# A change to a kernel

A Trainium2 kernel in Tile for eight cores. Each change is traced through the code before it is run; then its result is given, and at the end why.

## The inputs

From the reference program:

~~~python
kernel_name = 'mk_recurrent_d1_jaxref_r4_cca3bb'
~~~

The reference program's inputs, by name, type and shape, before any split over the cores:

~~~text
L0_attn_x: bfloat16 [4, 512, 512]
L0_attn_W_Q: bfloat16 [16, 512, 128]
L0_attn_W_K: bfloat16 [16, 512, 128]
L0_attn_W_V: bfloat16 [16, 512, 128]
L0_attn_W_O: bfloat16 [16, 128, 512]
L0_attn_b_Q: bfloat16 [16, 128]
L0_attn_b_K: bfloat16 [16, 128]
L0_attn_b_V: bfloat16 [16, 128]
L0_attn_b_O: bfloat16 [512]
L0_ffn_gate_w: bfloat16 [1408, 512]
L0_ffn_up_w: bfloat16 [1408, 512]
L0_ffn_down_w: bfloat16 [512, 1408]
L0_ffn_gate_s: bfloat16 [1408]
L0_ffn_up_s: bfloat16 [1408]
L0_ffn_down_s: bfloat16 [512]
~~~

## The kernel

This version passes the check below.

~~~python
import math
import concourse.bass as bass
import concourse.libnrt as libnrt
from concourse import mybir
from concourse.masks import make_identity
from concourse.replica_groups import get_dma_mask_from_physical
AF = mybir.ActivationFunctionType
ALU = mybir.AluOpType
AX = mybir.AxisListType
ET = mybir.EngineType
BF = mybir.dt.bfloat16
F32 = mybir.dt.float32
ALL = ("core_a", "core_b", "hbm")
NH = 8
NI = 176
NC_I = 11
SC = 1.0 / math.sqrt(128.0)
LO, HI = 1e-25, 1e20
def input_shard_spec():
    return {
        "L0_attn_x": (("core_a", "core_b"), None, None),
        "L0_attn_W_Q": ("hbm", None, None),
        "L0_attn_W_K": ("hbm", None, None),
        "L0_attn_W_V": ("hbm", None, None),
        "L0_attn_W_O": ("hbm", None, None),
        "L0_attn_b_Q": ("hbm", None),
        "L0_attn_b_K": ("hbm", None),
        "L0_attn_b_V": ("hbm", None),
        "L0_ffn_gate_w": (ALL, None),
        "L0_ffn_up_w": (ALL, None),
        "L0_ffn_down_w": (ALL, None),
        "L0_ffn_gate_s": (ALL,),
        "L0_ffn_up_s": (ALL,),
        "L0_ffn_down_s": (ALL,),
    }
def _target(arm, r):
    node = arm.pa.node_id
    lg = arm.logical - arm.logical % 8 + r
    pa = libnrt.PhysicalAddress.from_phys(libnrt.logical_to_physical_core_id(lg, node), node)
    return pa, get_dma_mask_from_physical(arm.pa.phys, pa.phys)
def _nbits(m):
    return bin(m).count("1")
def kernel(tc, ins, outs):
    nc = tc.nc
    I = {k[3:]: v for k, v in ins.items()}
    out = outs[0]
    x = I["attn_x"]
    with tc.sbuf_pool(name="const", bufs=1) as cp, tc.sbuf_pool(name="work", bufs=3) as wp, \
            tc.psum_pool(name="ps", bufs=2) as pp:
        x_sb = cp.tile([128, 4, 512], BF, name="x_sb")
        xm = cp.tile([128, 2, 512], BF, name="xm")
        vec = cp.tile([16, 128], BF, name="vec")
        gw = cp.tile([88, 2, 512], BF, name="gw")
        uw = cp.tile([88, 2, 512], BF, name="uw")
        raw = cp.tile([128, 2, 4, 176], BF, name="raw")
        gub = cp.tile([128, 2, 176], BF, name="gub")
        dw = cp.tile([64, 1408], BF, name="dw")
        fsc = cp.tile([64, 1], BF, name="fsc")
        fsf = cp.tile([64, 1], F32, name="fsf")
        WQ = cp.tile([128, NH, 512], BF, name="WQ")
        WK = cp.tile([128, NH, 512], BF, name="WK")
        WV = cp.tile([128, NH, 512], BF, name="WV")
        WO = cp.tile([128, NH, 512], BF, name="WO")
        bO = cp.tile([128, 512], BF, name="bO")
        mine = cp.tile([128, 2112], BF, name="mine")
        every = cp.tile([128, 8, 2112], BF, name="every")
        xn = cp.tile([128, 4, 512], BF, name="xn")
        xnT = cp.tile([128, 4, 512], BF, name="xnT")
        xnTm = cp.tile([128, 4, 256], BF, name="xnTm")
        bVb = cp.tile([128, NH, 128], BF, name="bVb")
        acc = cp.tile([128, 4, 512], F32, name="acc")
        sp = cp.tile([128, 4, 512], BF, name="sp")
        srecv = cp.tile([128, 2, 512], BF, name="srecv")
        stot = cp.tile([128, 2, 512], BF, name="stot")
        yg = cp.tile([128, 2, 512], BF, name="yg")
        gr = cp.tile([128, 8, 2, 512], BF, name="gr")
        for t, eng in ((0, nc.sync), (3, nc.scalar), (1, nc.sync), (2, nc.sync)):
            eng.dma_start(out=x_sb[:, t, :], in_=x[0, 128 * t:128 * t + 128, :])
        for w, wname in ((gw, "ffn_gate_w"), (uw, "ffn_up_w")):
            nc.sync.dma_start(out=w[:], in_=I[wname].rearrange("(a p) d -> p a d", a=2))
        def wload(dst, name, lo, hi):
            nc.sync.dma_start(out=dst[:, lo:hi, :],
                              in_=I[name][lo:hi].rearrange("h (p c) e -> p h (c e)", p=128))
        for lo, hi in ((0, 1), (1, 2), (2, 4), (4, 6), (6, 7), (7, 8)):
            wload(WQ, "attn_W_Q", lo, hi)
            wload(WK, "attn_W_K", lo, hi)
            wload(WV, "attn_W_V", lo, hi)
            if lo == 0:
                for k, bname in enumerate(("attn_b_Q", "attn_b_K")):
                    nc.sync.dma_start(out=vec[8 * k:8 * k + 8, :], in_=I[bname][:, :])
                nc.sync.dma_start(out=bVb[:], in_=I["attn_b_V"].rearrange("(o h) e -> o h e", o=1).broadcast_to([128, NH, 128]))
                for k, sname in enumerate(("ffn_gate_s", "ffn_up_s")):
                    nc.sync.dma_start(out=gub[:, k, :],
                                      in_=I[sname].rearrange("(o i) -> o i", o=1).broadcast_to([128, 176]))
            if lo == 1:
                nc.sync.dma_start(out=dw[:], in_=I["ffn_down_w"][:, :])
            nc.sync.dma_start(out=WO[:, lo:hi, :], in_=I["attn_W_O"][lo:hi].rearrange("h e d -> e h d"))
        nc.sync.dma_start(out=bO[:], in_=I["attn_b_O"].rearrange("(o d) -> o d", o=1).broadcast_to([128, 512]))
        warm = cp.tile([128, 128], BF, name="warm")
        nc.vector.memset(warm[:], 0.0)
        tiny = cp.tile([128, 1], F32, name="tiny")
        nc.vector.memset(tiny[:], 1.0)
        mhalf = cp.tile([128, 1], F32, name="mhalf")
        nc.vector.memset(mhalf[:], -0.5)
        ident = cp.tile([128, 128], BF, name="ident")
        mv = cp.tile([128, 4, 2], F32, name="mv")
        rstd = cp.tile([128, 4], F32, name="rstd")
        ve = cp.tile([128, 4], F32, name="ve")
        nmean = cp.tile([128, 1], F32, name="nmean")
        bcol = cp.tile([128, 16], F32, name="bcol")
        stt = [cp.tile([128, 6], F32, name=f"st{t}") for t in range(3)]
        scr = cp.tile([128, 512], BF, name="scr")
        etiny = cp.tile([128, 2], F32, name="etiny")
        def warmup(n):
            pwm = pp.tile([128, 128], F32, name="z", bufs=1)
            for _ in range(n):
                nc.tensor.matmul(pwm[:], warm[:], warm[:], start=True, stop=True)
        def bn(t):
            nc.vector.bn_stats(stt[t][:], x_sb[:, t, :])
        def aggr(t):
            nc.vector.bn_aggr(mv[:, t, :], stt[t][:])
        def rsq(t):
            eng = nc.gpsimd if t in (1, 3) else nc.vector
            eng.tensor_scalar(out=ve[:, t:t + 1], in0=mv[:, t, 1:2], scalar1=1e-5, scalar2=None, op0=ALU.add)
            nc.gpsimd.tensor_tensor(out=rstd[:, t:t + 1], in0=ve[:, t:t + 1], in1=mhalf[:], op=ALU.pow)
        def apply(t):
            nc.vector.tensor_scalar(out=xn[:, t, :], in0=x_sb[:, t, :], scalar1=mv[:, t, 0:1],
                                    scalar2=rstd[:, t:t + 1], op0=ALU.subtract, op1=ALU.mult)
        def act_mean(t):
            nc.scalar.activation(scr[:], x_sb[:, t, :], AF.Copy, scale=1.0 / 512, accum_out=mv[:, t, 0:1])
            nc.scalar.mul(nmean[:], mv[:, t, 0:1], -1.0 / math.sqrt(512.0))
        def act_var(t):
            nc.scalar.activation(scr[:], x_sb[:, t, :], AF.Square, bias=nmean[:], scale=1.0 / math.sqrt(512.0),
                                 accum_out=mv[:, t, 1:2])
        pxs = {}
        def xtr(t):
            px = pxs[t] = (pp.tile([128, 4, 128], BF, name="pt") if t in (0, 3) else
                           pp.tile([128, 4, 128], BF, name="z", bufs=1))
            xv = xn[:, t, :].rearrange("p (d c) -> p d c", c=4)
            for c in range(4):
                nc.tensor.transpose(px[:, c, :], xv[:, :, c], ident[:])
        def xev(t, eng):
            (nc.vector.tensor_copy if eng == "v" else nc.scalar.copy)(out=xnT[:, :, 128 * t:128 * t + 128], in_=pxs[t][:])
        p0 = {}
        def proj0(t):
            lo, hi = 128 * t, 128 * t + 128
            for nm, W in (("q", WQ), ("k", WK), ("v", WV)):
                if nm not in p0:
                    p0[nm] = pp.tile([128, 512], F32, name="s", bufs=3)
                for c in range(4):
                    w, xx = W[:, 0, 128 * c:128 * c + 128], xnT[:, c, lo:hi]
                    if nm == "v":
                        w, xx = xx, w
                    nc.tensor.matmul(p0[nm][:, lo:hi], w, xx, start=c == 0, stop=c == 3)
        pgu = [pp.tile([128, 4, 256], BF, name="pj") for _ in range(2)]
        def gu_tr(k, a):
            wv = (gw, uw)[k][:, a, :].rearrange("p (d c) -> p d c", c=4)
            for c in range(4):
                nc.tensor.transpose(pgu[k][:, c, 88 * a:88 * a + 88], wv[:, :, c], ident[0:88, 0:88])
        def gu_ev(k):
            nc.scalar.copy(out=raw[:, k, :, :], in_=pgu[k][:, :, 0:176])
        def gu_scale(k):
            nc.gpsimd.tensor_tensor(out=mine[:, 704 * k:704 * k + 704].rearrange("p (c i) -> p c i", c=4),
                                    in0=raw[:, k, :, :], in1=gub[:, k, :].unsqueeze(1).broadcast_to([128, 4, 176]),
                                    op=ALU.mult)
        with tc.manual_schedule(engines={ET.PE, ET.DVE, ET.Activation, ET.Pool}):
            nc.scalar.activation(etiny[:, 0:1], tiny[:], AF.Exp)
            make_identity(nc, ident[:])
            cap = cp.tile([128, 128], BF, name="cap")
            nc.gpsimd.memset(cap[:], 3e38)
            nc.gpsimd.affine_select(out=cap[:], in_=cap[:], pattern=[[1, 128]], compare_op=ALU.is_ge, fill=0.0,
                                    base=0, channel_multiplier=-1)
            warmup(36)
            act_mean(3)
            bn(0)
            aggr(0)
            rsq(0)
            bn(1)
            aggr(1)
            rsq(1)
            apply(0)
            act_var(3)
            rsq(3)
            gu_tr(0, 0)
            xtr(0)
            bn(2)
            xev(0, "a")
            gu_tr(0, 1)
            gu_tr(1, 0)
            gu_tr(1, 1)
            apply(1)
            aggr(2)
            rsq(2)
            mask = cp.tile([128, 512], BF, name="mask")
            nc.gpsimd.memset(mask[:], 0.0)
            nc.gpsimd.affine_select(out=mask[:, 384:512], in_=mask[:, 384:512], pattern=[[-1, 128]],
                                    compare_op=ALU.is_ge, fill=1e30, base=0, channel_multiplier=1)
            pid_p = nc.gpsimd.partition_id()
            half_p = pid_p % 2
            nc.gpsimd.dma_start(out=fsc[:], in_=I["ffn_down_s"].rearrange("(p a) -> p a", a=1))
            nc.gpsimd.dma_start(out=xm[:], in_=x[0, bass.ds(half_p * 256, 256), :].rearrange("(t p) d -> p t d", p=128))
            xtr(1)
            proj0(0)
            xev(1, "a")
            apply(3)
            xtr(3)
            proj0(1)
            xev(3, "a")
            gu_ev(0)
            gu_ev(1)
            apply(2)
            xtr(2)
            pv = pp.tile([128, 16], BF, name="pt")
            nc.tensor.transpose(pv[:], vec[:], ident[0:16, 0:16])
            xev(2, "v")
            proj0(3)
            nc.vector.tensor_scalar(out=bcol[:, 0:8], in0=pv[:, 0:8], scalar1=SC, scalar2=None, op0=ALU.mult)
            nc.vector.tensor_copy(out=bcol[:, 8:16], in_=pv[:, 8:16])
            proj0(2)
        def ffn_scale():
            gu_scale(0)
            gu_scale(1)
            nc.gpsimd.tensor_copy(out=fsf[:], in_=fsc[:])
            dv = dw[:].rearrange("p (r i) -> p r i", r=8)
            for lo, hi, i0, i1 in ((0, 1024, 0, 128), (1024, 1408, 128, 176)):
                nc.gpsimd.tensor_scalar(out=ds_[:, lo:hi].rearrange("p (r i) -> p r i", r=8), in0=dv[:, :, i0:i1],
                                        scalar1=fsf[:], scalar2=None, op0=ALU.mult)
        def ffn_down():
            pw = pp.tile([128, NC_I, 64], BF, name="pt")
            for c in range(NC_I):
                nc.tensor.transpose(pw[:, c, :], ds_[:, 128 * c:128 * c + 128], ident[0:64, 0:64])
            nc.scalar.copy(out=mine[:, 1408:2112].rearrange("p (c h) -> p c h", c=NC_I), in_=pw[:])
        ds_ = cp.tile([64, 1408], BF, name="ds_")
        ffn_scale()
        with tc.collective(replica_groups=[list(range(8))], shared_outs=[every[:], srecv[:], gr[:]], sems=5) as cc:
            sW, sS, sA, sB, sC = cc.sems
            ev = every
            left = cp.tile([128, 2, 4, 384], BF, name="left")
            ones = cp.tile([128, 1], BF, name="ones")
            nc.gpsimd.memset(ones[:], 1.0)
            ri = cp.tile([128, 4 * NH], F32, name="ri")
            TOFF = (0, 512, 896, 1152)
            st_ = {h: {} for h in range(NH)}
            def proj_q(h):
                pq = pp.tile([128, 512], F32, name="pj")
                for c in range(4):
                    nc.tensor.matmul(pq[:], WQ[:, h, 128 * c:128 * c + 128], xnT[:, c, :], start=c == 0, stop=c == 3)
                return pq
            def evac_q(h, pq):
                QT = wp.tile([128, 512], BF, name="QT")
                nc.scalar.activation(QT[:], pq[:], AF.Identity, bias=bcol[:, h:h + 1], scale=SC)
                st_[h]["QT"] = QT
            def proj_k(h):
                pk = pp.tile([128, 512], F32, name="pj")
                for c in range(4):
                    nc.tensor.matmul(pk[:], WK[:, h, 128 * c:128 * c + 128], xnT[:, c, :], start=c == 0, stop=c == 3)
                evac_k(h, pk)
            def evac_k(h, pk):
                KT = wp.tile([128, 512], BF, name="KT")
                nc.scalar.activation(KT[:], pk[:], AF.Identity, bias=bcol[:, 8 + h:9 + h])
                st_[h]["KT"] = KT
            def proj_v(h):
                pvv = pp.tile([128, 4, 128], F32, name="pj")
                for t in range(4):
                    for c in range(4):
                        nc.tensor.matmul(pvv[:, t, :], xnT[:, c, 128 * t:128 * t + 128],
                                         WV[:, h, 128 * c:128 * c + 128], start=c == 0, stop=c == 3)
                evac_v(h, pvv[:])
            def evac_v(h, pvv):
                V = st_[h]["V"] = wp.tile([128, 4, 128], BF, name="V")
                nc.vector.tensor_tensor(out=V[:], in0=pvv, in1=bVb[:, h, :].unsqueeze(1).broadcast_to([128, 4, 128]), op=ALU.add)
            def scores(h, js):
                d = st_[h]
                if "PT" not in d:
                    d["PT"] = wp.tile([128, 1280], BF, name="PT", bufs=2)
                PT = d["PT"]
                o0, o1 = TOFF[js[0]], TOFF[js[-1]] + 512 - 128 * js[-1]
                ps = pp.tile([128, 512], F32, name="s", bufs=3)
                for j in js:
                    n = 512 - 128 * j
                    o = TOFF[j] - o0
                    nc.tensor.matmul(ps[:, o:o + n], d["KT"][:, 128 * j:128 * j + 128], d["QT"][:, 128 * j:512],
                                     start=True, stop=True)
                nc.scalar.activation(PT[:, o0:o1], ps[:, 0:o1 - o0], AF.Exp)
                for j in js:
                    nc.vector.tensor_tensor(out=PT[:, TOFF[j]:TOFF[j] + 128], in0=PT[:, TOFF[j]:TOFF[j] + 128],
                                            in1=cap[:], op=ALU.min)
            def sums(h, eng=nc.gpsimd):
                PT = st_[h]["PT"]
                sm = st_[h]["sm"] = wp.tile([128, 384], BF, name="sm", bufs=2)
                eng.tensor_tensor(out=sm[:], in0=PT[:, 128:512], in1=PT[:, 512:896], op=ALU.add)
                eng.tensor_tensor(out=sm[:, 128:384], in0=sm[:, 128:384], in1=PT[:, 896:1152], op=ALU.add)
                eng.tensor_tensor(out=sm[:, 256:384], in0=sm[:, 256:384], in1=PT[:, 1152:1280], op=ALU.add)
            def rowsum(h):
                pr = pp.tile([128, 4], F32, name="pt")
                for i in range(4):
                    if "sm" not in st_[h]:
                        for j in range(i + 1):
                            o = TOFF[j] + 128 * (i - j)
                            nc.tensor.matmul(pr[:, i:i + 1], st_[h]["PT"][:, o:o + 128], ones[:], start=j == 0, stop=j == i)
                        continue
                    src = st_[h]["sm"][:, 128 * i - 128:128 * i] if i else st_[h]["PT"][:, 0:128]
                    nc.tensor.matmul(pr[:, i:i + 1], src, ones[:], start=True, stop=True)
                nc.vector.reciprocal(ri[:, 4 * h:4 * h + 4], pr[:])
            def pvmm(h):
                d = st_[h]
                pz = pp.tile([128, 512], F32, name="z", bufs=1)
                for j in range(4):
                    n = 512 - 128 * j
                    nc.tensor.matmul(pz[:, 128 * j:512], d["V"][:, j, :], d["PT"][:, TOFF[j]:TOFF[j] + n],
                                     start=j == 0, stop=j == 3)
                d["zT"] = wp.tile([128, 512], BF, name="zT", bufs=2)
                nc.scalar.copy(out=d["zT"][:], in_=pz[:])
            def w_o(h, ts, r=None, tag="pt", aside=False):
                for t in ts:
                    pw = pp.tile([128, 512], F32, name=tag, bufs=None if tag == "pt" else 1)
                    nc.tensor.matmul(pw[:], st_[h]["zT"][:, 128 * t:128 * t + 128], WO[:, h, :], start=True, stop=True)
                    dst = (sp if h == NH - 1 else acc)[:, t, :]
                    sc = 1.0 if r is None else r[:, 4 * h + t:4 * h + t + 1]
                    if aside:
                        tmp = wp.tile([128, 512], F32, name="tmp", bufs=2)
                        nc.scalar.activation(tmp[:], pw[:], AF.Copy, scale=sc)
                        nc.gpsimd.tensor_tensor(out=dst, in0=tmp[:], in1=acc[:, t, :], op=ALU.add)
                    elif h == 0:
                        nc.vector.tensor_scalar(out=dst, in0=pw[:], scalar1=sc, scalar2=None, op0=ALU.mult)
                    else:
                        nc.vector.scalar_tensor_tensor(out=dst, in0=pw[:], scalar=sc, in1=acc[:, t, :], op0=ALU.mult, op1=ALU.add)
            def safe_attention():
                POFF = (0, 128, 384, 768)
                QT, KT, P, PT, V, zT = (cp.tile(sh, BF, name="safe_" + nm) for nm, sh in (
                    ("QT", [128, 512]), ("KT", [128, 512]), ("P", [128, 1280]), ("PT", [128, 1280]),
                    ("V", [128, 4, 128]), ("zT", [128, 512])))
                mn, rs, rc = (cp.tile([128, 4], F32, name="safe_" + nm) for nm in ("mn", "rs", "rc"))
                nc.vector.memset(acc[:], 0.0)
                with tc.For_i(0, NH, 1) as h:
                    wq, wk, wv, wo, bv = (w[:, bass.ds(h, 1), :].rearrange("p o e -> p (o e)") for w in (WQ, WK, WV, WO, bVb))
                    bq, bk = bcol[:, bass.ds(h, 1)], bcol[:, bass.ds(h + 8, 1)]
                    for dst, w, bias, sc in ((QT, wq, bq, SC), (KT, wk, bk, 1.0)):
                        pq = pp.tile([128, 512], F32, name="pj")
                        for c in range(4):
                            nc.tensor.matmul(pq[:], w[:, 128 * c:128 * c + 128], xnT[:, c, :], start=c == 0, stop=c == 3)
                        nc.scalar.activation(dst[:], pq[:], AF.Identity, bias=bias, scale=sc)
                    pvv = pp.tile([128, 4, 128], F32, name="pj")
                    for t in range(4):
                        for c in range(4):
                            nc.tensor.matmul(pvv[:, t, :], xnT[:, c, 128 * t:128 * t + 128], wv[:, 128 * c:128 * c + 128],
                                             start=c == 0, stop=c == 3)
                    nc.vector.tensor_tensor(out=V[:], in0=pvv[:], in1=bv.unsqueeze(1).broadcast_to([128, 4, 128]), op=ALU.add)
                    for i in range(4):
                        n = 128 * (i + 1)
                        ps = pp.tile([128, 512], F32, name="s", bufs=3)
                        nc.tensor.matmul(ps[:, :n], QT[:, 128 * i:128 * i + 128], KT[:, :n], start=True, stop=True)
                        nc.vector.scalar_tensor_tensor(out=ps[:, :n], in0=ps[:, :n], scalar=-1.0, in1=mask[:, 512 - n:512],
                                                       op0=ALU.mult, op1=ALU.add)
                        nc.vector.tensor_reduce(out=mn[:, i:i + 1], in_=ps[:, :n], op=ALU.min, axis=AX.X)
                        nc.scalar.activation(P[:, POFF[i]:POFF[i] + n], ps[:, :n], AF.Exp, bias=mn[:, i:i + 1], scale=-1.0,
                                             accum_out=rs[:, i:i + 1])
                    nc.vector.reciprocal(rc[:], rs[:])
                    for i in range(4):
                        n = 128 * (i + 1)
                        nc.vector.tensor_scalar(out=P[:, POFF[i]:POFF[i] + n], in0=P[:, POFF[i]:POFF[i] + n],
                                                scalar1=rc[:, i:i + 1], scalar2=None, op0=ALU.mult)
                    for js in ((0, 1), (2, 3)):
                        o0, o1 = TOFF[js[0]], TOFF[js[-1]] + 512 - 128 * js[-1]
                        pa = pp.tile([128, 1024], BF, name="pt")
                        for j in js:
                            for i in range(j, 4):
                                o = TOFF[j] - o0 + 128 * (i - j)
                                nc.tensor.transpose(pa[:, o:o + 128], P[:, POFF[i] + 128 * j:POFF[i] + 128 * j + 128], ident[:])
                        nc.vector.tensor_copy(out=PT[:, o0:o1], in_=pa[:, 0:o1 - o0])
                    pz = pp.tile([128, 512], F32, name="s", bufs=3)
                    for j in range(4):
                        nc.tensor.matmul(pz[:, 128 * j:512], V[:, j, :], PT[:, TOFF[j]:TOFF[j] + 512 - 128 * j],
                                         start=j == 0, stop=j == 3)
                    nc.scalar.copy(out=zT[:], in_=pz[:])
                    for t in range(4):
                        pw = pp.tile([128, 512], F32, name="pt")
                        nc.tensor.matmul(pw[:], zT[:, 128 * t:128 * t + 128], wo, start=True, stop=True)
                        nc.vector.tensor_tensor(out=acc[:, t, :], in0=pw[:], in1=acc[:, t, :], op=ALU.add)
                nc.vector.tensor_copy(out=sp[:], in_=acc[:])
                nc.scalar.activation(etiny[:, 1:2], tiny[:], AF.Silu)
            ok = cp.tile([128, 2, 4 * NH], F32, name="ok")
            okb = cp.tile([128, 1], BF, name="okb")
            flag = cp.tile([1, 1], mybir.dt.int32, name="flag")
            def check_a():
                nc.vector.tensor_scalar(out=ok[:, 0, :], in0=ri[:], scalar1=LO, scalar2=None, op0=ALU.is_ge)
                nc.vector.scalar_tensor_tensor(out=ok[:, 1, :], in0=ri[:], scalar=HI, in1=ok[:, 0, :], op0=ALU.is_le, op1=ALU.mult)
                nc.vector.tensor_reduce(out=okb[:], in_=ok[:, 1, :], op=ALU.min, axis=AX.X)
            def check_b():
                pf = pp.tile([1, 1], F32, name="pt")
                nc.tensor.matmul(pf[:], okb[:], ones[:], start=True, stop=True)
                nc.vector.tensor_scalar(out=flag[:], in0=pf[:], scalar1=127.5, scalar2=None, op0=ALU.is_lt)
                return flag
            with tc.manual_schedule(engines={ET.PE, ET.DVE, ET.Activation}):
                evac_q(0, p0["q"])
                evac_k(0, p0["k"])
                evac_v(0, p0["v"][:].rearrange("p (t e) -> p t e", t=4))
                evac_q(1, proj_q(1))
                scores(0, (0,))
                scores(0, (1,))
                proj_k(1)
                scores(0, (2, 3))
                proj_v(1)
            sums(0, nc.vector)
            for h in range(1, NH - 1):
                scores(h, (0,))
                scores(h, (1,))
                if h > 1:
                    w_o(h - 2, (2,), ri)
                evac_q(h + 1, proj_q(h + 1))
                scores(h, (2, 3))
                sums(h)
                if h > 1:
                    w_o(h - 2, (3,), ri)
                pvmm(h - 1)
                proj_k(h + 1)
                rowsum(h - 1)
                if h == 2:
                    ffn_down()
                    nW = cc.remote_dma_broadcast_einops(every[:], mine[:], remote_sem=sW, repeat="R p f -> S p R f")
                w_o(h - 1, (0,), ri)
                proj_v(h + 1)
                w_o(h - 1, (1,), ri)
                if h == 5:
                    cc.wait_inc(sW, nW, acquire=[every[:]])
                    nc.gpsimd.tensor_copy(out=xnTm[:], in_=xnT[:, :, bass.ds(half_p * 256, 256)])
                    for k in range(2):
                        for q in range(4):
                            o = 704 * k + 176 * q + 128
                            nc.gpsimd.tensor_copy(out=left[:, k, q, :].rearrange("p (r j) -> p r j", r=8), in_=ev[:, :, o:o + 48])
            hds = [cp.tile([128, NC_I, 128], BF, name=f"hd{t}") for t in range(2)]
            def gu_mm(tt, g, k):
                tk = slice(128 * tt, 128 * tt + 128)
                cs = range(4 * g, min(4 * g + 4, NC_I))
                pd = pp.tile([128, 512], F32, name="s", bufs=3) if k == 0 else \
                    pp.tile([128, 512], F32, name="pj" if tt == 0 else "pt")
                for n, c in enumerate(cs):
                    for q in range(4):
                        wt = (ev[:, c, 704 * k + 176 * q:704 * k + 176 * q + 128] if c < 8
                              else left[:, k, q, 128 * (c - 8):128 * (c - 7)])
                        nc.tensor.matmul(pd[:, 128 * n:128 * n + 128], wt, xnTm[:, q, tk], start=q == 0, stop=q == 3)
                return pd
            def gu_act(tt, g, pg):
                w = 128 * min(4, NC_I - 4 * g)
                sg = wp.tile([128, 512], BF, name="sg")
                nc.scalar.activation(sg[:, :w], pg[:, :w], AF.Silu)
                return sg
            def gu_mul(tt, g, pu, sg):
                n = min(4, NC_I - 4 * g)
                nc.vector.tensor_tensor(out=hds[tt][:, 4 * g:4 * g + n, :].rearrange("p c t -> p (c t)"), in0=pu[:, :128 * n],
                                        in1=sg[:, :128 * n], op=ALU.mult)
            def gate_up(tt, g):
                pg, pu = gu_mm(tt, g, 0), gu_mm(tt, g, 1)
                gu_mul(tt, g, pu, gu_act(tt, g, pg))
            PIECES = (((0, 512),), ((0, 256), (256, 512)))
            SEMS = ((sA,), (sB, sC))
            def dn_mm(tt, c0, c1, pdn, cs=range(NC_I)):
                for c in cs:
                    nc.tensor.matmul(pdn[:, :c1 - c0], hds[tt][:, c, :],
                                     ev[:, c0 // 64:c1 // 64, 1408 + 64 * c:1408 + 64 * c + 64],
                                     start=c == 0, stop=c == NC_I - 1)
            def dn_ev(tt, c0, c1, pdn):
                w = c1 - c0
                gg = wp.tile([128, 512], BF, name="gg")
                nc.scalar.activation(gg[:, :w], pdn[:, :w], AF.Silu)
                nc.vector.tensor_tensor(out=yg[:, tt, c0:c1], in0=gg[:, :w], in1=stot[:, tt, c0:c1], op=ALU.mult)
                nc.vector.tensor_tensor(out=gr[:, 0, tt, c0:c1], in0=yg[:, tt, c0:c1], in1=xm[:, tt, c0:c1], op=ALU.add)
            def send(tt):
                ov = out.rearrange("b (s t p) d -> t p (b s) d", s=2, t=2)[tt]
                for arm in tc.SwitchCoreId([ET.Pool, ET.SP], n=128):
                    me = arm.logical % 8
                    if not me and tt:
                        for c0, c1 in PIECES[tt]:
                            nc.sync.dma_start(out=ov[:, 0, c0:c1], in_=gr[:, 0, tt, c0:c1])
                    for (c0, c1), sem in zip(PIECES[tt], SEMS[tt]):
                        if me:
                            pa, m = _target(arm, 0)
                            cc.remote_dma_fused([bass.RemoteDMATransfer(
                                dma_engine_mask=m, srcs=[yg[:, tt, c0:c1], xm[:, tt, c0:c1]],
                                dsts=[bass.Dst(gr[:, me, tt, c0:c1], rid=pa.rid, pnc=pa.pnc, write_sem=sem.sem)], alu_op=1)])
                        else:
                            yo = gr[:, tt:, tt, c0:c1]
                            tot = 0
                            for r in range(1, 8):
                                pa, _ = _target(arm, r)
                                tot += _nbits(get_dma_mask_from_physical(pa.phys, arm.pa.phys))
                            cc.wait_inc(sem, tot, acquire=[yo])
                            nc.sync.dma_start(out=ov[:, tt:, c0:c1], in_=yo)
            L = NH - 1
            with tc.manual_schedule(engines={ET.PE, ET.DVE, ET.Activation}):
                scores(L, (0,))
                scores(L, (1,))
                w_o(L - 2, (2,), ri)
                pg0 = gu_mm(0, 0, 0)
                scores(L, (2, 3))
                w_o(L - 2, (3,), ri)
                pvmm(L - 1)
                rowsum(L - 1)
                nc.scalar.activation(etiny[:, 1:2], ri[:, 4 * L - 1:4 * L], AF.Silu)
                pu0 = gu_mm(0, 0, 1)
                w_o(L - 1, (0,), ri)
                rowsum(L)
                sg0 = gu_act(0, 0, pg0)
                pvmm(L)
                w_o(L - 1, (1,), ri)
                check_a()
                pg1 = gu_mm(0, 1, 0)
                w_o(L - 1, (2,), ri)
                w_o(L - 1, (3,), ri, "z", True)
                sg1 = gu_act(0, 1, pg1)
                flag = check_b()
                gu_mul(0, 0, pu0, sg0)
                pu1 = gu_mm(0, 1, 1)
                w_o(L, (2,), ri)
                w_o(L, (0,), ri, "z", True)
                pg2 = gu_mm(0, 2, 0)
                sg2 = gu_act(0, 2, pg2)
                w_o(L, (3,), ri)
                w_o(L, (1,), ri, "pt", True)
                gu_mul(0, 1, pu1, sg1)
                pu2 = gu_mm(0, 2, 1)
                gu_mul(0, 2, pu2, sg2)
                bad = nc.values_load(flag[:], min_val=0, max_val=1,
                                     skip_runtime_bounds_check_because="flag is the result of a comparison")
                pd0 = pp.tile([128, 512], F32, name="z", bufs=1)
                with tc.If(bad == 1, preferred_fallthrough_block=False) as branch:
                    safe_attention()
                    dn_mm(0, 0, 512, pd0)
                with branch.Else():
                    dn_mm(0, 0, 512, pd0)
            spb = cp.tile([128, 2, 512], BF, name="spb")
            for arm in tc.SwitchCoreId([ET.Pool], n=128):
                me = arm.logical % 8
                pa, m = _target(arm, me ^ 1)
                oh = 1 - (me & 1)
                cc.remote_dma(srecv[:], sp[:, 2 * oh:2 * oh + 2, :], remote_sem=sS, pid=pa.pnc, routing_id=pa.rid,
                              dma_engine_mask=m)
                cc.wait_inc(sS, _nbits(m), acquire=[srecv[:]])
            for t in range(2):
                own = sp[:, bass.ds(half_p * 2 + t, 1), :].rearrange("p t d -> p (t d)")
                nc.gpsimd.tensor_tensor(out=spb[:, t, :], in0=own, in1=bO[:], op=ALU.add)
            nc.vector.tensor_tensor(out=stot[:], in0=spb[:], in1=srecv[:], op=ALU.add)
            dn_ev(0, 0, 512, pd0)
            send(0)
            for g in range(3):
                gate_up(1, g)
            pds = [pp.tile([128, 512], F32, name="pj") if k % 2 else pp.tile([128, 512], F32, name="s", bufs=3) for k in range(4)]
            with tc.manual_schedule(engines={ET.PE, ET.DVE, ET.Activation}):
                for k, cs in ((0, range(8)), (1, range(5)), (0, range(8, NC_I)), (1, range(5, NC_I))):
                    dn_mm(1, 128 * k, 128 * k + 128, pds[k], cs)
                    if cs[-1] == NC_I - 1:
                        dn_ev(1, 128 * k, 128 * k + 128, pds[k])
                for k in range(2, 4):
                    dn_mm(1, 128 * k, 128 * k + 128, pds[k])
                    dn_ev(1, 128 * k, 128 * k + 128, pds[k])
            send(1)
~~~

## The check

Each version is built for the chip and then run in the instruction-level simulator with its race detector on. The run must end, and the outputs must be finite and agree with the reference within bounds. A version can fail by a data race, a semaphore race, a deadlock, NaN or inf, wrong values, a read of memory that it has not written, or a refusal by the build. The simulator fills memory that was never written with NaN and refuses most reads of bytes that still belong to an earlier tile. Tile gives a tile its slot at its first write; tiles of one tag take their slots in the order in which the code first writes them, while other ready work may be reordered; a deadlock over slots is found when the kernel is built.

## Change 1, to the kernel above

~~~diff
--- before.py
+++ after.py
@@ -94,7 +94,9 @@
                                       in_=I[sname].rearrange("(o i) -> o i", o=1).broadcast_to([128, 176]))
             if lo == 1:
                 nc.sync.dma_start(out=dw[:], in_=I["ffn_down_w"][:, :])
-            nc.sync.dma_start(out=WO[:, lo:hi, :], in_=I["attn_W_O"][lo:hi].rearrange("h e d -> e h d"))
+            if lo in (0, 1, 2, 6):
+                lo, hi = (4, 8) if lo == 6 else (lo, hi)
+                nc.sync.dma_start(out=WO[:, lo:hi, :], in_=I["attn_W_O"][lo:hi].rearrange("h e d -> e h d"))
         nc.sync.dma_start(out=bO[:], in_=I["attn_b_O"].rearrange("(o d) -> o d", o=1).broadcast_to([128, 512]))
         warm = cp.tile([128, 128], BF, name="warm")
         nc.vector.memset(warm[:], 0.0)
~~~

### Trace

1. The diff has one hunk, in the weight-loading loop.
   - The unconditional `nc.sync.dma_start(out=WO[:, lo:hi, :], ...)` becomes conditional on `lo in (0, 1, 2, 6)`.
   - For `lo == 6` the pair is rebound to `(4, 8)` before the load.
   - It touches only the SBUF tile `WO` ([128, 8, 512] bf16, pool `const`, `bufs=1`) and the SP queue. No PSUM bank, pool tag, explicit semaphore or tile shape changes.

2. Coverage of `WO`: is some head never written? The loop pairs are (0,1), (1,2), (2,4), (4,6), (6,7), (7,8).
   - Trip 1 loads head 0, trip 2 loads head 1, and trip 3 loads heads 2 and 3.
   - Trip 4 has `lo` = 4, which is not in the tuple, so nothing is loaded.
   - Trip 5 has `lo` = 6, becomes (4, 8) and loads heads 4, 5, 6 and 7.
   - Trip 6 has `lo` = 7 and loads nothing.
   - The union is 0 to 7, each head once. No byte is left as NaN and no byte is written twice.

3. Does rebinding `lo, hi` damage something else in the trip or the next one? In trip 5 `wload(WQ, "attn_W_Q", lo, hi)` and its K and V partners stand above the rebind, so they run with (6, 7). The tests `if lo == 0:` and `if lo == 1:` also stand above it, so biases, scales and `dw` load as before. The `for` draws its next pair from the literal tuple, so trip 6 gets (7, 8) and `wload` fills heads 7 of WQ, WK and WV. After the loop, `lo` and `hi` end at 7 and 8. `proj0` assigns its own `lo, hi`, `ffn_scale` has its own loop variables, and `wload` takes them as parameters. No later line reads the outer pair.

4. Are source and destination of the larger DMA matched and legal? Destination `WO[:, 4:8, :]` is 128 partitions by 4 by 512. Source `I["attn_W_O"][4:8].rearrange("h e d -> e h d")` is e = 128, h = 4, d = 512, the same shape and order as the two-head form used at `lo` = 2. Dim 0 of the SBUF side is the partitions, and the later steps stay within a partition's row. Both are bf16, so nothing casts on an SP DMA. The last dim is a contiguous 1024-byte run, giving 128 × 4 = 512 runs over k = 16 engines, 32 each plus a completion descriptor. The Trainium skill's DMA page sets the HWDGE limit at 65,535 per engine, far off.

5. Can a consumer read heads 4 to 7 before they land? The reader is `nc.tensor.matmul(pw[:], st_[h]["zT"][:, 128 * t:128 * t + 128], WO[:, h, :], ...)` in `w_o`. Its trace position follows every load. Tile records the read after write on `WO` and makes the PE wait for the DMA covering that slice. For h = 4 the matmul first appears in the h = 5 trip; it now waits on the four-head load. The same DMA page says a full completion count means that all the data landed, so one wait covers head 4 and the others. `safe_attention` reads `WO[:, bass.ds(h, 1), :]` with a dynamic index; it too is traced after all the loads.

6. Could the later issue of heads 4 and 5 close a cycle? The moved load is on SP, behind `wload(..., 6, 7)`. Those loads write never-reused `bufs=1` tiles and read external inputs, so none waits on compute. `nc.sync` is not among the engines of either `manual_schedule`. The SP arms in `send` come long after. PE may stall on head 4, but every item it stalls on can proceed alone, so no deadlock forms.

7. Do the two dropped DMAs strand a wait? No explicit `then_inc` or count refers to them. Tile derives the completion waits from the DMAs that exist. `nW`, `_nbits(m)` and `tot` count remote traffic only, and `WO` takes no part in it. Space in SBUF is unchanged.

8. Numerics: each head's matrix reaches the same slot `WO[:, h, :]`, so every product and sum keeps its operands and order. On `bO`, the line after the loop is untouched.

9. No fault is found. The riskiest new access is the PE read of `WO[:, 4, :]` and `WO[:, 5, :]`, whose load moved to trip 5; it closes with `lo, hi = (4, 8) if lo == 6 else (lo, hi)`, which covers them, and with Tile's dependency on that DMA. The forecast is that the version passes, with at most a changed load time.

Verdict before the run: it passes the check (chance of passing: 96 in 100).

### Result

The version passed the check.

## Why change 1 passed

A near version read memory that it had not written, or went out of bounds:

~~~text
concourse.bass_interp.WorkerFailure: Worker process crashed during simulation: 1 (exit code 1), 2 (exit code 1), 3 (exit code 1), 4 (exit code 1), 5 (exit code 1), 6 (exit code 1), 7 (exit code 1), 8 (exit code 1)
Worker 1 raised RuntimeError: Attempt to read data for sbuf tensor WO_116 (id: 19) accessed memory that's uninitialized
(The other workers' errors are in this exception's `raised`, and on stderr.)
~~~

From that version to this one:

~~~diff
--- before.py
+++ after.py
@@ -96,5 +96,5 @@
                 nc.sync.dma_start(out=dw[:], in_=I["ffn_down_w"][:, :])
             if lo in (0, 1, 2, 6):
-                lo = min(lo, 4)
+                lo, hi = (4, 8) if lo == 6 else (lo, hi)
                 nc.sync.dma_start(out=WO[:, lo:hi, :], in_=I["attn_W_O"][lo:hi].rearrange("h e d -> e h d"))
         nc.sync.dma_start(out=bO[:], in_=I["attn_b_O"].rearrange("(o d) -> o d", o=1).broadcast_to([128, 512]))
~~~

The change replaces six WO loads by four, so it could break most easily in which heads those four write. WO has one buffer and nothing else fills it: `WO[:, h, :]` in `w_o` reads all eight heads. With `lo, hi = (4, 8) if lo == 6 else (lo, hi)` the trips write heads 0, 1, 2–3 and 4–7, so every head is written once before it is read. Tile orders each matmul after the DMA that covers its slice.

The near version had `lo = min(lo, 4)` in that place. At `lo` = 6 it gave 4 but left `hi` at 7, so the load covered heads 4 to 6. The trip with `lo` = 7 is outside `(0, 1, 2, 6)`, so head 7 was never written. Its message names exactly that tensor: "sbuf tensor WO_116 ... accessed memory that's uninitialized". The message does not name the reader; likely it is a `w_o(L, ...)` matmul, with L = 7. The rebinding comes after the `wload` calls and the loop takes a fresh pair on each trip, so WQ, WK and WV are unaffected. The rule, that `WO` may not be read here where it was not written, comes from the check and the message.

On a chip. No chip run of this version is shown, and a pass in the simulator leaves that open.

The trace in hindsight. The forecast was right. Step 2 decided it: its union of heads 0 to 7 is what the near version lacked at head 7. Step 3 rightly cleared the rebinding, and step 4's count holds: 128 × 4 = 512 runs, 32 on each of 16 engines. One detail is false: step 6 says "either `manual_schedule`", but the code has four such blocks; its point holds, since none of them lists SP among its engines. The pass settles, in the simulator only, the doubts of steps 5 and 6 about late heads and a cycle; the ordering in step 5 rests on Tile's tracked dependencies. Step 9 named heads 4 and 5 as the riskiest read; the near version's fault lay in head 7, which step 2 had covered.

To carry over. When loads of one tile are merged under a condition that skips loop trips, list the slices that each remaining trip writes, with both bounds after any rebinding, and compare their union with every slice that is read.
